# Buffer re-layout with earlier weight loads, one shared-FFN pass fewer, and an LSTM schedule that trails the block pipeline by two steps

A Trainium2 kernel in raw Bass, reviewed for correctness before it was run.

## The reference

~~~python
import numpy as np
import jax
import jax.numpy as jnp
def _softmax(x, axis=-1):
    return jax.nn.softmax(x, axis=axis)
def _gelu(x):
    return jax.nn.gelu(x, approximate=True)
def _silu(x):
    return jax.nn.silu(x)
def _sigmoid(x):
    return jax.nn.sigmoid(x)
def _layernorm(x, axis=-1, eps=1e-05):
    m = jnp.mean(x, axis=axis, keepdims=True)
    v = jnp.var(x, axis=axis, keepdims=True)
    return (x - m) / jnp.sqrt(v + eps)
def _scatter_add(tgt, idx, src, axis=0):
    return tgt.at[idx].add(src)
def _segment_sum(src, seg, n):
    return jax.ops.segment_sum(src, seg, n)
kernel_name = 'mk_adaln_ffn_d2_seqx_r4_a8d453'
def setup_inputs(seed: int=0):
    np.random.seed(seed)
    _w = jnp.asarray
    def _rec_inputs():
        import jax
        import jax.numpy as jnp
        _rk = jax.random.key(seed)
        x = -0.0002928 + 1 * jax.random.normal(jax.random.fold_in(_rk, 1), (16, 256, 256), jnp.float32)
        _lenS = 256 - jax.random.randint(jax.random.fold_in(_rk, 7), (16,), 0, max(1, 256 // 4) + 1, jnp.int32)
        _lenS2 = 256 - jax.random.randint(jax.random.fold_in(_rk, 8), (16,), 0, max(1, 256 // 4) + 1, jnp.int32)
        cond_1024 = 0.0061147 + 1.02565 * jax.random.normal(jax.random.fold_in(_rk, 11), (16, 256), jnp.float32)
        return (x, cond_1024)
    x, cond_1024 = _rec_inputs()
    def _L0_cond_setup():
        import jax, jax.numpy as jnp
        import numpy as np
        D, HS, HE, E, K = (256, 512, 256, 8, 2)
        B, T = (4, 256)
        N_SHARED = 1
        key = jax.random.key(seed)
        ks = jax.random.split(key, 9)
        g = lambda k, shape, s: jax.random.normal(k, shape, jnp.float32) * s
        return {'x': g(ks[0], (B, T, D), 1.0), 't_emb': g(ks[1], (B, D), 1.0), 'router_W': g(ks[2], (2 * D, E), 0.01), 'router_bias': jnp.zeros((E,), jnp.float32), 'w1': g(ks[3], (D, HS), 0.02), 'w3': g(ks[4], (D, HS), 0.02), 'w2': g(ks[5], (HS, D), 0.02), 'W1e': g(ks[6], (E, D, HE), 0.02), 'W2e': g(ks[7], (E, HE, D), 0.02)}
    _L0_cond_all = _L0_cond_setup()
    _L0_cond_in = {k: v for k, v in _L0_cond_all.items() if k in ('router_W', 'router_bias', 'w1', 'w3', 'w2', 'W1e', 'W2e')}
    del _L0_cond_all
    def _L0_ffn_setup():
        import jax, jax.numpy as jnp
        import numpy as np
        TOPK = 8
        BN_EPS = 1e-05
        key = jax.random.key(seed)
        ks = jax.random.split(key, 5)
        b, n, d = (2, 256, 256)
        h, nk, kd = (8, 64, 128)
        ne = nk * nk
        scale = 0.02
        return {'inputs': jax.random.normal(ks[0], (b, n, d), jnp.float32), 'gamma': jnp.ones((d,), jnp.float32), 'beta': jnp.zeros((d,), jnp.float32), 'w_q': jax.random.normal(ks[1], (2 * h * kd, d), jnp.float32) * scale, 'keys': jax.random.normal(ks[2], (h, nk, 2, kd), jnp.float32) * scale, 'key_in': jax.random.normal(ks[3], (ne, d), jnp.float32) * scale, 'key_out': jax.random.normal(ks[4], (ne, d), jnp.float32) * scale}
    _L0_ffn_all = _L0_ffn_setup()
    _L0_ffn_in = {k: v for k, v in _L0_ffn_all.items() if k in ('gamma', 'beta', 'w_q', 'keys', 'key_in', 'key_out')}
    del _L0_ffn_all
    def _L1_cond_setup():
        import jax, jax.numpy as jnp
        import numpy as np
        import math
        D = 256
        H = 256
        key = jax.random.key(seed)
        k1, k2, k3, k4 = jax.random.split(key, 4)
        x = jax.random.normal(k1, (64, 128, D), dtype=jnp.float32)
        h0 = jax.random.normal(k2, (64, H), dtype=jnp.float32)
        Wx = jax.random.normal(k3, (D, 4 * H), dtype=jnp.float32) / math.sqrt(D)
        Wh = jax.random.normal(k4, (H, 4 * H), dtype=jnp.float32) / math.sqrt(H)
        b = jnp.zeros((4 * H,), dtype=jnp.float32)
        return {'x': x, 'h0': h0, 'Wx': Wx, 'Wh': Wh, 'b': b}
    _L1_cond_all = _L1_cond_setup()
    _L1_cond_in = {k: v for k, v in _L1_cond_all.items() if k in ('Wx', 'Wh', 'b')}
    del _L1_cond_all
    def _L1_ffn_setup():
        import jax, jax.numpy as jnp
        import numpy as np
        D = 256
        H = 16
        DK = D // H
        E = 8
        DFF = 4 * D
        TOPK = 2
        EPS = 1e-05
        def _layernorm(x, g, b):
            m = jnp.mean(x, axis=-1, keepdims=True)
            v = jnp.mean(jnp.square(x - m), axis=-1, keepdims=True)
            return (x - m) * jax.lax.rsqrt(v + EPS) * g + b
        key = jax.random.key(seed)
        ks = jax.random.split(key, 16)
        s_in = 1.0 / np.sqrt(D)
        s_ff = 1.0 / np.sqrt(DFF)
        return {'x': jax.random.normal(ks[0], (2, 512, D), dtype=jnp.float32), 'ln1_g': jnp.ones((D,), jnp.float32), 'ln1_b': jnp.zeros((D,), jnp.float32), 'w_qkv': jax.random.normal(ks[1], (D, 3 * D), jnp.float32) * s_in, 'b_qkv': jnp.zeros((3 * D,), jnp.float32), 'w_o': jax.random.normal(ks[2], (D, D), jnp.float32) * s_in, 'b_o': jnp.zeros((D,), jnp.float32), 'ln2_g': jnp.ones((D,), jnp.float32), 'ln2_b': jnp.zeros((D,), jnp.float32), 'gate_w': jax.random.normal(ks[3], (D, E), jnp.float32) * s_in, 'gate_b': jnp.zeros((E,), jnp.float32), 'W1': jax.random.normal(ks[4], (E, D, DFF), jnp.float32) * s_in, 'b1': jnp.zeros((E, DFF), jnp.float32), 'W2': jax.random.normal(ks[5], (E, DFF, D), jnp.float32) * s_ff, 'b2': jnp.zeros((E, D), jnp.float32)}
    _L1_ffn_all = _L1_ffn_setup()
    _L1_ffn_in = {k: v for k, v in _L1_ffn_all.items() if k in ('ln1_g', 'ln1_b', 'w_qkv', 'b_qkv', 'w_o', 'b_o', 'ln2_g', 'ln2_b', 'gate_w', 'gate_b', 'W1', 'b1', 'W2', 'b2')}
    del _L1_ffn_all
    return {'x': x, 'cond_1024': cond_1024, 'L0_cond_router_W': _L0_cond_in['router_W'], 'L0_cond_router_bias': _L0_cond_in['router_bias'], 'L0_cond_w1': _L0_cond_in['w1'], 'L0_cond_w3': _L0_cond_in['w3'], 'L0_cond_w2': _L0_cond_in['w2'], 'L0_cond_W1e': _L0_cond_in['W1e'], 'L0_cond_W2e': _L0_cond_in['W2e'], 'L0_ffn_gamma': _L0_ffn_in['gamma'], 'L0_ffn_beta': _L0_ffn_in['beta'], 'L0_ffn_w_q': _L0_ffn_in['w_q'], 'L0_ffn_keys': _L0_ffn_in['keys'], 'L0_ffn_key_in': _L0_ffn_in['key_in'], 'L0_ffn_key_out': _L0_ffn_in['key_out'], 'L1_cond_Wx': _L1_cond_in['Wx'], 'L1_cond_Wh': _L1_cond_in['Wh'], 'L1_cond_b': _L1_cond_in['b'], 'L1_ffn_ln1_g': _L1_ffn_in['ln1_g'], 'L1_ffn_ln1_b': _L1_ffn_in['ln1_b'], 'L1_ffn_w_qkv': _L1_ffn_in['w_qkv'], 'L1_ffn_b_qkv': _L1_ffn_in['b_qkv'], 'L1_ffn_w_o': _L1_ffn_in['w_o'], 'L1_ffn_b_o': _L1_ffn_in['b_o'], 'L1_ffn_ln2_g': _L1_ffn_in['ln2_g'], 'L1_ffn_ln2_b': _L1_ffn_in['ln2_b'], 'L1_ffn_gate_w': _L1_ffn_in['gate_w'], 'L1_ffn_gate_b': _L1_ffn_in['gate_b'], 'L1_ffn_W1': _L1_ffn_in['W1'], 'L1_ffn_b1': _L1_ffn_in['b1'], 'L1_ffn_W2': _L1_ffn_in['W2'], 'L1_ffn_b2': _L1_ffn_in['b2']}
def reference(x, cond_1024, L0_cond_router_W, L0_cond_router_bias, L0_cond_w1, L0_cond_w3, L0_cond_w2, L0_cond_W1e, L0_cond_W2e, L0_ffn_gamma, L0_ffn_beta, L0_ffn_w_q, L0_ffn_keys, L0_ffn_key_in, L0_ffn_key_out, L1_cond_Wx, L1_cond_Wh, L1_cond_b, L1_ffn_ln1_g, L1_ffn_ln1_b, L1_ffn_w_qkv, L1_ffn_b_qkv, L1_ffn_w_o, L1_ffn_b_o, L1_ffn_ln2_g, L1_ffn_ln2_b, L1_ffn_gate_w, L1_ffn_gate_b, L1_ffn_W1, L1_ffn_b1, L1_ffn_W2, L1_ffn_b2):
    import jax
    import jax.numpy as jnp
    def _L0_cond_ref(x, t_emb, router_W, router_bias, w1, w3, w2, W1e, W2e):
        import jax, jax.numpy as jnp
        import numpy as np
        D, HS, HE, E, K = (256, 512, 256, 8, 2)
        B, T = (4, 256)
        N_SHARED = 1
        Bb, Tt, C = x.shape
        xf = x.reshape(-1, C)
        tf = jnp.broadcast_to(t_emb[:, None, :], (Bb, Tt, C)).reshape(-1, C)
        N = xf.shape[0]
        shared = jax.nn.silu(xf @ w1) * (xf @ w3) @ w2
        s = jax.nn.sigmoid((jnp.concatenate([xf, tf], axis=-1) @ router_W).astype(jnp.float32))
        sel_scores = s + router_bias
        _, topk_idx = jax.lax.top_k(sel_scores, K)
        s_sel = jnp.take_along_axis(s, topk_idx, axis=1)
        denom = s_sel.sum(axis=1, keepdims=True)
        gates = jnp.where(denom > 1e-09, s_sel / (denom + 1e-09), 1.0 / K).astype(x.dtype)
        combine = jnp.zeros((N, E), x.dtype).at[jnp.arange(N)[:, None], topk_idx].add(gates)
        h = jax.nn.gelu(jnp.einsum('nc,ech->enh', xf, W1e), approximate=False)
        y = jnp.einsum('enh,ehc->enc', h, W2e)
        routed = jnp.einsum('ne,enc->nc', combine, y)
        return ((shared + routed) / (N_SHARED + K)).reshape(Bb, Tt, C)
    def _L0_ffn_ref(inputs, gamma, beta, w_q, keys, key_in, key_out):
        import jax, jax.numpy as jnp
        import numpy as np
        TOPK = 8
        BN_EPS = 1e-05
        b, n, d = inputs.shape
        h, nk, _, kd = keys.shape
        k = TOPK
        x = inputs.reshape(b * n, d)
        mu = jnp.mean(x, axis=0)
        var = jnp.mean(jnp.square(x - mu), axis=0)
        xn = (x - mu) * jax.lax.rsqrt(var + BN_EPS) * gamma + beta
        q = (xn @ w_q.T).reshape(b, n, 2, h, kd).transpose(2, 0, 1, 3, 4)
        sim = jnp.einsum('pbnhd,hkpd->pbnhk', q, keys)
        s, i = jax.lax.top_k(sim, k)
        sx, sy = (s[0], s[1])
        ix, iy = (i[0], i[1])
        all_scores = (sx[..., :, None] + sy[..., None, :]).reshape(b, n, h, k * k)
        all_idx = (ix[..., :, None] * nk + iy[..., None, :]).reshape(b, n, h, k * k)
        scores, pk = jax.lax.top_k(all_scores, k)
        idx = jnp.take_along_axis(all_idx, pk, axis=-1)
        w_down = key_in[idx]
        w_up = key_out[idx]
        o = jnp.einsum('bnd,bnhkd->bnhk', inputs, w_down)
        o = jax.nn.gelu(o, approximate=False) * jax.nn.softmax(scores, axis=-1)
        return jnp.einsum('bnhk,bnhkd->bnd', o, w_up)
    def _L1_cond_ref(x, h0, Wx, Wh, b):
        import jax, jax.numpy as jnp
        import numpy as np
        import math
        D = 256
        H = 256
        Hdim = h0.shape[1]
        xW = jnp.einsum('ntd,dk->ntk', x, Wx) + b
        c0 = jnp.zeros_like(h0)
        def step(carry, xw_t):
            prev_h, prev_c = carry
            a = xw_t + prev_h @ Wh
            i = jax.nn.sigmoid(a[:, :Hdim])
            f = jax.nn.sigmoid(a[:, Hdim:2 * Hdim])
            o = jax.nn.sigmoid(a[:, 2 * Hdim:3 * Hdim])
            g = jnp.tanh(a[:, 3 * Hdim:])
            next_c = f * prev_c + i * g
            next_h = o * jnp.tanh(next_c)
            return ((next_h, next_c), next_h)
        xW_t = jnp.swapaxes(xW, 0, 1)
        _, hs = jax.lax.scan(step, (h0, c0), xW_t)
        hn = jnp.swapaxes(hs, 0, 1)
        return hn
    def _L1_ffn_ref(x, ln1_g, ln1_b, w_qkv, b_qkv, w_o, b_o, ln2_g, ln2_b, gate_w, gate_b, W1, b1, W2, b2):
        import jax, jax.numpy as jnp
        import numpy as np
        D = 256
        H = 16
        DK = D // H
        E = 8
        DFF = 4 * D
        TOPK = 2
        EPS = 1e-05
        def _layernorm(x, g, b):
            m = jnp.mean(x, axis=-1, keepdims=True)
            v = jnp.mean(jnp.square(x - m), axis=-1, keepdims=True)
            return (x - m) * jax.lax.rsqrt(v + EPS) * g + b
        B, S, _ = x.shape
        h = _layernorm(x, ln1_g, ln1_b)
        qkv = h @ w_qkv + b_qkv
        q, k, v = jnp.split(qkv, 3, axis=-1)
        q = q.reshape(B, S, H, DK)
        k = k.reshape(B, S, H, DK)
        v = v.reshape(B, S, H, DK)
        scores = jnp.einsum('bqhd,bkhd->bhqk', q, k) / np.sqrt(DK)
        attn = jax.nn.softmax(scores, axis=-1)
        o = jnp.einsum('bhqk,bkhd->bqhd', attn, v).reshape(B, S, D)
        x = x + o @ w_o + b_o
        h = _layernorm(x, ln2_g, ln2_b).reshape(B * S, D)
        logits = h @ gate_w + gate_b
        topv, topi = jax.lax.top_k(logits, TOPK)
        gw = jax.nn.softmax(topv, axis=-1)
        ew = jnp.sum(jax.nn.one_hot(topi, E, dtype=h.dtype) * gw[..., None], axis=1)
        hid = jax.nn.relu(jnp.einsum('td,edf->etf', h, W1) + b1[:, None, :])
        out_e = jnp.einsum('etf,efd->etd', hid, W2) + b2[:, None, :]
        moe = jnp.einsum('etd,te->td', out_e, ew)
        return x + moe.reshape(B, S, D)
    x = x + _L0_ffn_ref(_L0_cond_ref(x, cond_1024, L0_cond_router_W, L0_cond_router_bias, L0_cond_w1, L0_cond_w3, L0_cond_w2, L0_cond_W1e, L0_cond_W2e), L0_ffn_gamma, L0_ffn_beta, L0_ffn_w_q, L0_ffn_keys, L0_ffn_key_in, L0_ffn_key_out)
    x = x + _L1_ffn_ref(_L1_cond_ref(x, cond_1024, L1_cond_Wx, L1_cond_Wh, L1_cond_b), L1_ffn_ln1_g, L1_ffn_ln1_b, L1_ffn_w_qkv, L1_ffn_b_qkv, L1_ffn_w_o, L1_ffn_b_o, L1_ffn_ln2_g, L1_ffn_ln2_b, L1_ffn_gate_w, L1_ffn_gate_b, L1_ffn_W1, L1_ffn_b1, L1_ffn_W2, L1_ffn_b2)
    return x
_drawn_inputs = setup_inputs
def setup_inputs(seed=0):
    import zlib
    import numpy as np
    out = dict(_drawn_inputs(seed))
    spreads = {'L0_cond_router_bias': (0.0, 0.8),
     'L0_ffn_gamma': (1.0, 0.6),
     'L0_ffn_beta': (0.0, 0.8),
     'L1_cond_b': (0.0, 0.1),
     'L1_ffn_ln1_g': (1.0, 0.2),
     'L1_ffn_ln1_b': (0.0, 0.1),
     'L1_ffn_b_qkv': (0.0, 0.1),
     'L1_ffn_b_o': (0.0, 0.1),
     'L1_ffn_ln2_g': (1.0, 0.2),
     'L1_ffn_ln2_b': (0.0, 0.1),
     'L1_ffn_gate_b': (0.0, 0.1),
     'L1_ffn_b1': (0.0, 0.525),
     'L1_ffn_b2': (0.0, 0.369)}
    factors = {'L0_cond_router_W': 8.0,
     'L0_cond_w1': 8.0,
     'L0_cond_w3': 8.0,
     'L0_cond_w2': 8.0,
     'L0_cond_W1e': 8.0,
     'L0_cond_W2e': 8.0,
     'L0_ffn_w_q': 8.0,
     'L0_ffn_keys': 8.0,
     'L0_ffn_key_in': 8.0,
     'L0_ffn_key_out': 8.0}
    for name, (base, spread) in spreads.items():
        noise = np.random.default_rng([zlib.crc32(name.encode()), seed]).standard_normal(out[name].shape)
        drawn = base * np.exp(spread * noise) if base else spread * noise
        out[name] = jnp.asarray(drawn.astype(out[name].dtype))
    for name, factor in factors.items():
        out[name] = (out[name] * factor).astype(out[name].dtype)
    return out
~~~

## The kernel before

This version passed the check below.

Parts that the change does not touch are left out, as marked.

~~~python
import concourse.bass as bass
from concourse import mybir
from contextlib import ExitStack
NB, T, D = 16, 256, 256
N = NB * T
class Program:
    def __init__(self, nc, ctx):
        self.nc, self.ctx = nc, ctx
        self.q = {k: [] for k in ("tensor", "vector", "scalar", "gpsimd", "sync")}
        self.sem = {k: ctx.enter_context(nc.semaphore("s_" + k)) for k in self.q}
        self.count = {k: 0 for k in self.q}
        self.seen = {k: {} for k in self.q}
        self.nsem = 0
        self.dma_count = {}
        self.dsems = []
    def wait(self, eng, after):
        for tok in after:
            if tok is None:
                continue
            sem, v = tok
            if self.seen[eng].get(id(sem), 0) < v:
                self.seen[eng][id(sem)] = v
# ... lines 23 to 32 left out
    def new_sem(self, name):
        s = self.ctx.enter_context(self.nc.semaphore(name))
# ... lines 35 to 50 left out
class Arena:
    def __init__(self, t, words):
        self.t, self.words, self.at = t, words, 0
    def take(self, *dims, dt=None):
        n = 1
        for d in dims:
            n *= d
        half = dt is not None and mybir.dt.size(dt) == 2
        w = (n + 1) // 2 if half else n
        w = (w + 7) // 8 * 8
        v = self.t[:, self.at:self.at + w]
        self.at += w
        assert self.at <= self.words, (self.at, self.words)
        if dt is not None:
            v = v.bitcast(dt)
        v = v[:, 0:n]
        if len(dims) == 2:
# ... lines 68 to 73 left out
def build(nc, I, out, dbg=None):
    f32, f16, u32 = mybir.dt.float32, mybir.dt.float16, mybir.dt.uint32
    ALU, ACT, AX = mybir.AluOpType, mybir.ActivationFunctionType, mybir.AxisListType
    WORDS = 53200
    ctx = ExitStack()
    with ctx:
        P = Program(nc, ctx)
        arena = Arena(ctx.enter_context(nc.sbuf_tensor("arena", [128, WORDS], f32)), WORDS)
        ps = ctx.enter_context(nc.psum_tensor("ps", [128, 4096], f32))
        x1d = nc.dram_tensor("x1_scratch", [T, NB, D], f32, kind="Internal").ap()
        x2d = nc.dram_tensor("x2_scratch", [32, 128, D], f32, kind="Internal").ap()
        xsd = nc.dram_tensor("xs_scratch", [9216, D], f32, kind="Internal").ap()
        ysd = nc.dram_tensor("ys_scratch", [9216, D], f32, kind="Internal").ap()
        op, dma = P.op, P.dma
        take = arena.take
        def take_at(at, *dims, dt=None):
            keep, arena.at = arena.at, at
            v = take(*dims, dt=dt)
            arena.at = keep
            return v
# ... lines 94 to 116 left out
        def mx8(o, i, *after):
            return op("vector", lambda e: e.max(o, i), *after)
        def ix8(o, m, v, *after):
            return op("vector", lambda e: e.max_index(o, m, v), *after)
        def recip(o, i, *after):
            return op("vector", lambda e: e.reciprocal(o, i), *after)
        def load(tile, name, *after, eng="sync"):
            s = P.new_sem("l_" + name)
            return dma(eng, tile, I[name], s, *after)
# ... lines 126 to 129 left out
        ident = take(128)
        t_id = load(ident, "ident")
        iota8 = take(8)
        t_i8 = load(iota8, "iota8")
        epst = take(1)
        t_eps = op("vector", lambda e: e.memset(epst, 1e-5))
# ... lines 136 to 139 left out
        NBK = 72
        tri, ones, i72 = take(128), take(128), take(72)
        slot, g12, eid = take(2, 32, dt=u32), take(2, 32), take(72, dt=u32)
        base = arena.at
        xcT = take(2, N)
        after_a = arena.at
        xT, xtok, sh = take(2, N), take(32, 256), take(32, 256)
        zt = take_at(after_a + 16384, 2304)
        t_z = op("gpsimd", lambda e: e.memset(zt, 0.0))
        w1, w3, w2 = take(2, 512), take(2, 512), take(4, 256)
        we_at = arena.at
        W1e, W2e = take(8, 512), take(8, 512)
# ... lines 152 to 155 left out
        TL = take(8)
        sg, sl, m8, i8f = take(32, 8), take(32, 8), take(32, 8), take(32, 8)
        i8 = take(32, 8, dt=u32)
        o1, o2, oo = take(32, 8), take(32, 8), take(32, 8)
        cum, tot, pre_ = take(32, 8), take(32, 8), take(32, 8)
        cnt8, cntu, nb8, end8 = take(8), take(8, dt=u32), take(8), take(8)
        cmp_ = take(72, 8)
        sf, eidf = take(2, 32), take(72)
        dn, fl, rr = take(32), take(32), take(32)
        assert arena.at <= after_a
        arena.at = scratch
        t_r = [load(cT, "condT"), load(rW, "rW"), load(rb, "rb")]
        s_xT = [P.new_sem(f"xT{i}") for i in range(8)]
        t_xT = [dma("sync", xT[:, :, 512 * i:512 * i + 512], I["xT"][:, :, 512 * i:512 * i + 512], s_xT[i])
                for i in range(8)]
        t_w = [load(w1, "w1", t_xT[1]), load(w3, "w3"), load(w2, "w2")]
        t_tri = [load(tri, "tri"), load(i72, "iota72")]
        s_z = P.new_sem("zero")
        for i in range(8):
# ... lines 175 to 216 left out
                    P.q["gpsimd"].append(lambda e, m=m, k=k: e.indirect_dma_start(
                        xsd, bass.IndirectOffsetOnAxis(ap=slot[:, k, m:m + 1], axis=0), src[:, m], None)
                        .then_inc(s_sc, 16))
            return (s_sc, P.dma_count[id(s_sc)])
        def gather(dst, m, sem, *after):
            P.wait("gpsimd", after)
            for k in range(2):
                P.dma_count[id(sem)] += 16
                P.q["gpsimd"].append(lambda e, k=k: e.indirect_dma_start(
                    dst[:, k], None, ysd, bass.IndirectOffsetOnAxis(ap=slot[:, k, m:m + 1], axis=0)).then_inc(sem, 16))
            return (sem, P.dma_count[id(sem)])
        F = {"hs": None, "w2": None}
        t_sh = {}
        def shared(s):
            x_ = xT[:, :, 512 * s:512 * s + 512]
            for c in range(4):
                u = 2 * (c % 2)
                for w, b in ((w1, u), (w3, u + 1)):
                    for k in range(2):
                        t = mm(bank(b), w[:, k, 128 * c:128 * c + 128], x_[:, k, :], k == 0, k == 1, t_xT[s],
                               *t_w, *free[b], sig=(k == 1))
                    if b == u:
                        t_u = t
                t_si = act(silu_s, bank(u), ACT.Silu, t_u, F["hs"])
                F["hs"] = t_hs = tt(hs[:, c, :], silu_s, bank(u + 1), ALU.mult, t_si, t, F["w2"])
                free[u], free[u + 1] = (t_si,), (t_hs,)
            for j in range(4):
                b = 4 + j // 2
                for c in range(4):
                    t = mm(bank(b)[:, 256 * (j % 2):256 * (j % 2) + 256], hs[:, c, 128 * j:128 * j + 128],
                           w2[:, c, :], c == 0, c == 3, t_hs, *free[b], sig=(c == 3))
                if j % 2:
                    t_sh[s] = act(sh[:, 4 * s + j - 1:4 * s + j + 1, :], bank(b).rearrange("p (a b) -> p a b", a=2),
                                  ACT.Copy, t, t_zero)
                    free[b] = (t_sh[s],)
            F["w2"] = t
        shared(0)
        for k in range(2):
            t = mm(bank(7)[:, 0:8], cT[:, k, :], rW[:, 2 + k, :], k == 0, k == 1, *t_r, sig=(k == 1))
        t_TL = cp(TL, bank(7)[:, 0:8], t)
        free[7] = (t_TL,)
        for m in range(32):
            for k in range(2):
                t = mm(bank(6)[:, 8 * m:8 * m + 8], xT[:, k, 128 * m:128 * m + 128], rW[:, k, :], k == 0, k == 1,
                       t_xT[m // 4], sig=(m == 31 and k == 1))
        lg = bank(6)[:, 0:256].rearrange("p (a b) -> p a b", a=32)
        t = tt(sl, lg, TL.unsqueeze(1).to_broadcast([128, 32, 8]), ALU.add, t, t_TL)
        free[6] = (t,)
        t_s = act(sg, sl, ACT.Sigmoid, t)
        t = tt(sl, sg, rb.unsqueeze(1).to_broadcast([128, 32, 8]), ALU.add, t_s)
        for j in range(32):
            t1 = mx8(m8[:, j, :], sl[:, j, :], t)
        for j in range(32):
            t1 = ix8(i8[:, j, :], m8[:, j, :], sl[:, j, :], t1)
        t = cp(i8f, i8, t1)
        io = iota8.unsqueeze(1).to_broadcast([128, 32, 8])
        for k, o_ in enumerate((o1, o2)):
            t1 = tt(o_, i8f[:, :, k:k + 1].to_broadcast([128, 32, 8]), io, ALU.is_equal, t, t_i8)
            t1 = tt(oo, o_, sg, ALU.mult, t1)
            t1 = red(g12[:, k], oo, ALU.add, t1)
        t_sv = t1
        t_slot, t_eid = assign(o1, o2, oo, cum, tot, pre_, cnt8, cntu, nb8, end8, cmp_, sf, eidf, t_sv)
        t = tt(dn, g12[:, 0], g12[:, 1], ALU.add, t_eid)
        t = ts(fl, dn, 1e-9, None, ALU.is_gt, None, t)
        t = ts(rr, dn, 1e-9, None, ALU.add, None, t)
        t = recip(rr, rr, t)
        t = tt(rr, rr, fl, ALU.mult, t)
        t = ts(fl, fl, -0.5, 0.5, ALU.mult, ALU.add, t)
        t = tt(g12, g12, rr.unsqueeze(1).to_broadcast([128, 2, 32]), ALU.mult, t)
        t_g12 = tt(g12, g12, fl.unsqueeze(1).to_broadcast([128, 2, 32]), ALU.add, t)
        t_sc = scatter("scatter0", xtok, t_slot, t_zero, t_tok)
        for s in range(5):
            shared(s)
        NX = 8
        Wa1, Wa2 = [take(2, 256) for _ in range(2)], [take(2, 256) for _ in range(2)]
# ... lines 292 to 296 left out
        A = {"xs": {}, "xsr": [None] * NX, "w1": {}, "w2": {}, "w1r": [None, None], "w2r": [None, None],
# ... lines 298 to 315 left out
        def a_copy2(n):
            i = n % 2
            A["w2"][n] = op("vector", lambda e: e.tensor_copy(Wa2[i].rearrange("p a b -> p (a b)").unsqueeze(1),
                                                              W2e[:, bass.ds(a_reg[n], 1)]), A["w2r"][i])
        def a_up(n):
# ... lines 321 to 329 left out
        def a_down(n):
            i = n % 2
            for c in range(2):
                t = mm(bank(4 + i)[:, 0:256], hid[i][:, c], Wa2[i][:, c], c == 0, c == 1, A["hid"][n], A["w2"][n], *free[4 + i],
                       sig=(c == 1))
            A["w2r"][i] = A["hidr"][i] = t
# ... lines 336 to 354 left out
                a_load(n + 7)
        t_ys = list(A["y"])
        arena.at = after_a + 8192
        ya = [take(2, 256) for _ in range(16)]
        assert arena.at == after_a + 16384
        arena.at = we_at
        ya += [take(2, 256) for _ in range(16)]
        assert arena.at == we_at + 8192
        arena.at = WORDS - 256
        st = take(2, 8, 6)
        s_g = [P.new_sem(f"ag{i}") for i in range(8)]
        t_y = {}
        for m in range(32):
            t_y[m // 4] = gather(ya[m], m, s_g[m // 4], *t_ys)
        stats = []
        def combine(s):
            for m in range(4 * s, 4 * s + 4):
                t = stt(sh[:, m], ya[m][:, 0], g12[:, 0, m:m + 1], sh[:, m], ALU.mult, ALU.add, t_sh[s], t_y[s], t_g12)
                t = stt(sh[:, m], ya[m][:, 1], g12[:, 1, m:m + 1], sh[:, m], ALU.mult, ALU.add, t)
            while stats:
                c_, s_, o_, t_ = stats.pop(0)
                F["bn"] = op("vector", lambda e, c_=c_, s_=s_, o_=o_: e.bn_stats(st[:, c_, s_, :], o_), t_)
            for c in range(2):
                b = 6 + c
                for j in range(4):
                    t1 = tr(bank(b)[:, 128 * j:128 * j + 128], sh[:, 4 * s + j, 128 * c:128 * c + 128], t, *free[b],
                            sig=(j == 3))
                o = xcT[:, c, 512 * s:512 * s + 512]
                t_x = act(o, bank(b), ACT.Copy, t1, scale=1.0 / 3.0)
                free[b] = (t_x,)
                stats.append((c, s, o, t_x))
        shared(5)
        shared(6)
        combine(0)
        combine(1)
        shared(7)
        for s in range(2, 8):
            combine(s)
        for c_, s_, o_, t_ in stats:
            t_bn = op("vector", lambda e, c_=c_, s_=s_, o_=o_: e.bn_stats(st[:, c_, s_, :], o_), t_)
        mv0 = take(2, 2)
        for c in range(2):
            t = op("vector", lambda e, c=c: e.bn_aggr(mv0[:, c, :], st[:, c].rearrange("p a b -> p (a b)")), t_bn)
        barrier()
        arena.at = after_a
        ga = take(2)
        ba = take(2)
        gb = [load(ga, "gamma"), load(ba, "beta")]
        mv = take(2, 2)
        t = cp(mv, mv0, t)
        a_, b_ = take(2), take(2)
        t = act(a_, mv[:, :, 1], ACT.Sqrt, t, t_eps, bias=epst)
        t = recip(a_, a_, t)
        t = tt(a_, a_, ga, ALU.mult, t, *gb)
        t = tt(b_, mv[:, :, 0], a_, ALU.mult, t)
        t_ab = tt(b_, ba, b_, ALU.subtract, t)
        if dbg:
            s = P.new_sem("dbg0")
            dma("sync", dbg["xcT"], xcT, s)
        if dbg and dbg.get('upto') == 1:
            return finish()
        bf16 = mybir.dt.bfloat16
        Kc = take(2, 1024)
        Wx = take(2, 1024)
        W3 = take(3, 2, 1024, dt=bf16)
        lb = take(8)
        h0 = take(2, 16)
        mark = arena.at
        wq, kT, Wh = take(16, 256), take(16, 64), take(2, 1024)
        wr_ = take(2, 1024)
        t_k = [load(wq, "wq"), load(kT, "keysT")]
        t_wx = [load(Wx, "Wx"), load(Wh, "Wh"), load(lb, "lb"), load(h0, "h0T")]
        for c in range(2):
            for g in range(16):
                b = 2 * c + g // 8
                t = mm(bank(b)[:, 64 * (g % 8):64 * (g % 8) + 64], wq[:, g, 128 * c:128 * c + 128], kT[:, g, :],
                       True, True, *t_k, sig=(g % 8 == 7))
                if g % 8 == 7:
                    t_Kc = cp(Kc[:, c, 512 * (g // 8):512 * (g // 8) + 512], bank(b), t)
        t = ts(Wx[:, :, 768:1024], Wx[:, :, 768:1024], 2.0, None, ALU.mult, None, *t_wx)
        t = ts(lb[:, 6:8], lb[:, 6:8], 2.0, None, ALU.mult, None, t)
        t = ts(Wh[:, :, 0:768], Wh[:, :, 0:768], 0.5, None, ALU.mult, None, t)
        t = cp(W3[:, 0], Wh, t)
        t = tt(wr_, Wh, W3[:, 0], ALU.subtract, t)
        t = cp(W3[:, 1], wr_, t)
        t_W3 = tt(W3[:, 2], wr_, W3[:, 1], ALU.subtract, t)
        t_h0 = ts(h0, h0, 2.0, None, ALU.mult, None, t)
        barrier()
        arena.at = mark
        kin, kout = take(2, 32, 128), take(32, 256)
        t_kin, t_kout = load(kin, "kinT"), load(kout, "kout")
        iot = take(32, 64, dt=f16)
        t_iot = load(iot, "iota32")
        G = take(32, 128)
        X = take(128, 64, dt=f16)
        Y12 = take(2, 32, 64, dt=f16)
        xn = take(2, 128)
        S8, I8, I8f = take(16, 8), take(16, 8, dt=u32), take(16, 8)
        pr = take(8, 8, 8)
        sc, pk = take(8, 8), take(8, 8, dt=u32)
        ab, abf = take(2, 64, dt=u32), take(2, 64)
        eq = take(64, 8)
        ixy = take(2, 64)
        ge, es, ss = take(64), take(8, 8), take(8)
        Z = take(3, 2, 64)
        R3 = take(3, 64)
        xh16 = take(4, 64, dt=f16)
        xl16, wv = take(64, dt=f16), take(2, 64, dt=f16)
        xr = take(2, 256)
        x1 = take(2, 256)
        xW = take(2, 8, 8, 16)
        cst, gt, pre = take(2, 16), take(2, 8, 16), take(8, 16)
        m1, m2, th, hr = take(2, 16), take(2, 16), take(2, 16), take(2, 16)
        h3 = take(2, 2, 3, 16, dt=bf16)
        s_xr = [P.new_sem(f"xr{i}") for i in range(2)]
        s_x1 = [P.new_sem(f"x1{i}") for i in range(2)]
        t_c = op("vector", lambda e: e.memset(cst, 0.0))
        barrier()
        free = [()] * 8
        V = {"X_read": None, "G": [None] * 16, "out": [None] * 16, "xW": [None, None], "xW_read": [None, None],
             "xr": {}, "x1s": [None, None], "x1_read": [None, None]}
        NBLK = 32
        def gdense(blk, jp):
            b = 2 + jp % 2
            for i in range(2):
                for k in range(2):
                    t = mm(bank(b)[:, 128 * i:128 * i + 128], kin[:, k, 2 * jp + i, :], xcT[:, k, 128 * blk:128 * blk + 128],
                           k == 0, k == 1, t_kin, *free[b], sig=(i == 1 and k == 1))
            V["G"][jp] = act(G[:, 2 * jp:2 * jp + 2, :], bank(b)[:, 0:256].rearrange("p (a b) -> p a b", a=2), ACT.Gelu,
                             t, V["out"][jp])
            free[b] = (V["G"][jp],)
        def sim_xn(blk):
            n0 = 128 * blk
            for c in range(2):
                V["xn"] = act(xn[:, c, :], xcT[:, c, n0:n0 + 128], ACT.Identity, t_ab, V.get("xn_read"),
                              bias=b_[:, c:c + 1], scale=a_[:, c:c + 1])
        def sim_mm(h):
            for k in range(2):
                t = mm(bank(h), xn[:, k, :], Kc[:, k, 512 * h:512 * h + 512], k == 0, k == 1, V["xn"], t_Kc,
                       *free[h], sig=(k == 1))
            V["xn_read"] = V["sim"] = t
        def topk(blk):
            t1 = V["sim"]
            for g in range(16):
                t1 = mx8(S8[:, g, :], ps[:, 64 * g:64 * g + 64], V["sim"])
                if g % 4 == 3:
                    yield 0.5
            for g in range(16):
                t2 = ix8(I8[:, g, :], S8[:, g, :], ps[:, 64 * g:64 * g + 64], t1)
                if g % 4 == 3:
                    yield 0.5
            t1 = t2
            free[0] = free[1] = (t1,)
            t = cp(I8f, I8, t1)
            t1 = tt(pr, S8[:, 0:8, :].unsqueeze(3).to_broadcast([128, 8, 8, 8]),
                    S8[:, 8:16, :].unsqueeze(2).to_broadcast([128, 8, 8, 8]), ALU.add, t)
            yield 0.5
            prf = pr.rearrange("p a b c -> p a (b c)")
            for h in range(8):
                t1 = mx8(sc[:, h, :], prf[:, h, :], t1)
# ... lines 515 to 525 left out
            io = iota8.unsqueeze(1).to_broadcast([128, 64, 8])
            eqh = eq.rearrange("p (h r) a -> p h r a", h=8)
            for q in range(2):
                t1 = tt(eq, abf[:, q].unsqueeze(2).to_broadcast([128, 64, 8]), io, ALU.is_equal, t1)
                t1 = tt(eqh, eqh, I8f[:, 8 * q:8 * q + 8, :].unsqueeze(2).to_broadcast([128, 8, 8, 8]), ALU.mult, t1)
                t1 = red(ixy[:, q], eq, ALU.add, t1)
                yield 1
            t1 = ts(ge, ixy[:, 1], 32.0, None, ALU.is_ge, None, t1)
# ... lines 534 to 555 left out
        def xbuild():
            for i in range(4):
                t3 = tt(X[:, 32 * i:32 * i + 32, :], iot, xh16[:, i].unsqueeze(1).to_broadcast([128, 32, 64]),
                        ALU.is_equal, V["sp"], t_iot, V["X_read"])
                yield 1
            t3 = tt(Y12[:, 1], iot, xl16.unsqueeze(1).to_broadcast([128, 32, 64]), ALU.is_equal, V["sp"])
            yield 1
            for i in range(2):
                t3 = tt(Y12[:, i], Y12[:, 1], wv[:, i].unsqueeze(1).to_broadcast([128, 32, 64]), ALU.mult, t3)
                yield 1
            V["X"] = t3
        def wgroup(n):
# ... lines 568 to 570 left out
            for q in range(16):
                tk = 16 * r + q
                for i in range(2):
                    t = mm(bank(b)[:, 32 * q:32 * q + 32], X[p0:p0 + 64, :, tk], Y12[p0:p0 + 64, i, :, tk],
                           i == 0, i == 1, V["X"], *free[b], sig=(q == 15 and i == 1))
            gv = G[:, :, 64 * gI + 16 * r:64 * gI + 16 * r + 16]
# ... lines 577 to 579 left out
        def outmm(jp):
            for j in (2 * jp, 2 * jp + 1):
                t = mm(bank(7)[:, 0:256], G[:, j, :], kout[:, j, :], j == 0, j == 31, V["A"], t_kout, *free[7],
                       sig=(j % 2 == 1))
            V["out"][jp] = t
        def x1_add(blk):
# ... lines 586 to 588 left out
            V["x1s"][bb] = dma("sync", x1d[8 * blk:8 * blk + 8].rearrange("t b d -> (t b) d"), x1[:, bb], s_x1[bb], t_x1)
            if blk + 2 < NBLK:
                V["xr"][blk + 2] = dma("sync", xr[:, bb, :], I["xtb"][blk + 2], s_xr[bb], t_x1)
            V["x1"] = t_x1
        def x1_tr(blk):
            bb, n0 = blk % 2, 128 * blk
            for c in range(2):
# ... lines 596 to 598 left out
            free[7] = (V["x1"], V["x1T"])
        def xw(blk, hb):
            n0 = 128 * blk
            for c in range(4):
                for k in range(2):
                    t = mm(bank(7)[:, 128 * c:128 * c + 128], Wx[:, k, 512 * hb + 128 * c:512 * hb + 128 * c + 128],
                           xcT[:, k, n0:n0 + 128], k == 0, k == 1, V["x1T"], *free[7], sig=(k == 1 and c == 3))
            o = xW[:, blk % 2, :, 4 * hb:4 * hb + 4, :]
            t = tt(o, bank(7).rearrange("p (c t b) -> p t c b", c=4, b=16),
                   lb[:, 4 * hb:4 * hb + 4].unsqueeze(1).unsqueeze(3).to_broadcast([128, 8, 4, 16]), ALU.add, t,
                   V["xW_read"][blk % 2])
            free[7] = (t,)
            V["xW"][blk % 2] = t
        L = {"h": None, "c": t_c}
        def split_h(src, n, after):
# ... lines 614 to 617 left out
            L["h3"] = tt(h3[:, n, :, 2], hr, h3[:, n, :, 1], ALU.subtract, t2)
        split_h(h0, 0, t_h0)
        def step(t_):
            n = t_ % 2
            blk = t_ // 8
            o = bank(6)[:, 0:384].rearrange("p (c s) -> p c s", c=8)
            for w in range(3):
                for c in range(8):
                    for k in range(2):
                        mm(o[:, c, 16 * w:48], W3[:, w, k, 128 * c:128 * c + 128],
                           h3[:, n, k, 0:3 - w, :].rearrange("p a b -> p (a b)"), (w, c, k) == (0, 0, 0), False, L["h3"],
                           *free[6])
            t = mm(o[:, :, 0:16], ident, xW[:, blk % 2, t_ % 8], False, True, V["xW"][blk % 2], t_id, sig=True)
            if t_ % 8 == 7:
                V["xW_read"][blk % 2] = t
            t = red(pre, bank(6)[:, 0:384].rearrange("p (c s b) -> p c b s", c=8, s=3),
# ... lines 634 to 640 left out
            t3 = act(th, cst, ACT.Tanh, t1, scale=0.5)
            ho = xcT[:, :, 16 * t_:16 * t_ + 16]
            n1 = (t_ + 1) % 2
            L["h1"] = stt(h3[:, n1, :, 0], g[:, 4:6], 1.0, th, ALU.add, ALU.mult, t3)
            t4 = stt(ho, g[:, 4:6], 1.0, th, ALU.add, ALU.mult, t3, V["xW"][blk % 2])
            t4 = tt(hr, ho, h3[:, n1, :, 0], ALU.subtract, t4, L["h1"])
            t5 = cp(h3[:, n1, :, 1], hr, t4)
            L["h3"] = tt(h3[:, n1, :, 2], hr, h3[:, n1, :, 1], ALU.subtract, t5)
        def drive(gen, steps, total):
            at, every = 0.0, total / max(1, len(steps))
            steps = list(steps)
            for w in gen:
                at += w
                while steps and at >= every:
                    at -= every
                    step(steps.pop(0))
            for s_ in steps:
                step(s_)
        def run(gen):
            for _ in gen:
# ... lines 661 to 670 left out
        run(xbuild())
        def iteration(blk):
            more, past = blk + 1 < NBLK, blk > 0
            tk = topk(blk + 1) if more else iter(())
            xb = xbuild() if more else iter(())
            if past:
                x1_add(blk - 1)
            if more:
                sim_xn(blk + 1)
            for n in range(8):
                wgroup(n)
                yield 0.9
                if more and n < 2:
                    sim_mm(n)
                    yield 1.7
                if past and n == 1:
                    x1_tr(blk - 1)
                if past and n in (3, 5):
                    xw(blk - 1, n // 4)
                    yield 1.8
                if 2 <= n <= 5:
                    next(tk, None)
                    next(tk, None)
            for jp in range(16):
                outmm(jp)
                if more:
                    gdense(blk + 1, jp)
                    next(tk, None)
                    next(tk, None)
                    if jp == ZAT:
                        run(tk)
                        ztrans()
                    if jp > ZAT:
                        next(xb, None)
                        next(xb, None)
                yield 1.74 if more else 0.9
            run(xb)
        ZAT = 9
        for blk in range(NBLK):
            drive(iteration(blk), range(8 * blk - 16, 8 * blk - 8) if blk > 1 else [], 42)
        x1_add(NBLK - 1)
        for t_ in range(8 * NBLK - 16, 8 * NBLK - 8):
            step(t_)
            if t_ % 8 == 1:
                x1_tr(NBLK - 1)
            if t_ % 8 in (3, 5):
                xw(NBLK - 1, t_ % 8 // 4)
        for t_ in range(8 * NBLK - 8, 8 * NBLK):
            step(t_)
        t_x1s = list(V["x1s"])
        barrier()
        if dbg:
            dma("sync", dbg["hT"], xcT, P.new_sem("dbg1"))
        if dbg and dbg.get('upto') == 3:
            return finish()
        arena.at = after_a
        hall = take(32, 256)
        lnp = take(4, 2)
        qkv_at = arena.at
        wqkv, wo = take(2, 768), take(2, 256)
        bqk, msk = take(4), take(8)
        bv, bo = take(256), take(256)
        t_l = [load(lnp, "ln"), load(wqkv, "wqkv"), load(wo, "wo"), load(bqk, "bqk"), load(msk, "mask"), load(bv, "bv"),
               load(bo, "bo")]
        gw, gb_ = take(2, 8), take(8)
        t_g = [load(gw, "gate_w"), load(gb_, "gate_b")]
        lgt = take(32, 8)
        stt6, mv1, rstd = take(32, 6), take(32, 2), take(32)
        free = [()] * 8
        hT = xcT.rearrange("p c (t b) -> p c t b", b=16)
        for m in range(32):
            q, thf = m // 2, m % 2
            b = m % 4
            for c in range(2):
                t = tr(bank(b)[:, 128 * c:128 * c + 128], hT[:, c, 128 * thf:128 * thf + 128, q], *free[b],
                       sig=(c == 1))
            t = act(hall[:, m], bank(b)[:, 0:256], ACT.Copy, t, scale=0.5)
            free[b] = (t,)
            t = op("vector", lambda e, m=m: e.bn_stats(stt6[:, m], hall[:, m]), t)
            t = op("vector", lambda e, m=m: e.bn_aggr(mv1[:, m], stt6[:, m]), t)
        t = act(rstd, mv1[:, :, 1], ACT.Sqrt, t, t_eps, bias=epst)
        t_rstd = recip(rstd, rstd, t)
        barrier()
        arena_m = arena.at
# ... lines 755 to 759 left out
        NP = 4
        Pp = [take(2, 256) for _ in range(NP)]
        PT = [take(4, 128) for _ in range(NP)]
# ... lines 763 to 767 left out
        NXB = 4
# ... lines 769 to 773 left out
        R = {k: None for k in ("xh", "h1T", "kT", "on", "oT", "h2")}
        Q = {"q": [None, None], "k": [None, None], "v": [None, None], "S": [None, None], "PV": [None, None],
             "rs": [None, None]}
        def pre(sq):
# ... lines 778 to 792 left out
            for c in (2, 3, 0, 1):
# ... lines 794 to 796 left out
                if c < 2:
                    t = ts(qT[i][:, c], bank(0)[:, 0:256], bqk[:, c:c + 1], 0.25, ALU.add, ALU.mult, t, Q["S"][i])
                else:
                    t = act(kT_[:, c - 2], bank(0)[:, 0:256], ACT.Identity, t, R["kT"], bias=bqk[:, c:c + 1])
                    t_k = t
                free[0] = (t,)
                yield
            Q["q"][i] = t
            for h in range(16):
                t = op("gpsimd", lambda e, h=h: e.tensor_scalar(kM[i][:, h], kT_[:, h // 8], msk[:, h % 8:h % 8 + 1], None,
                                                                ALU.mult), t_k, Q["S"][i])
            Q["k"][i] = R["kT"] = t
            for j in range(2):
                for k in range(2):
# ... lines 811 to 883 left out
        def scores(n):
# ... lines 885 to 890 left out
            nm_ = nm[n % NP]
            t1 = red(nm_, bank(b).rearrange("p (a b) -> p a b", a=2), ALU.max, t, t_e.get(n - NP), neg=True)
            for hh in range(2):
                t2 = act(Pp[n % NP][:, hh], bank(b)[:, 256 * hh:256 * hh + 256], ACT.Exp, t1, t_tr.get(n - NP),
# ... lines 895 to 920 left out
        NU = 16 * 16
        gp, gq = iter(()), iter(())
        for n in range(NU + 3):
            if n < NU:
                if n % 16 == 0:
                    for _ in gp:
                        pass
                    gp = pre(n // 16 + 1) if n // 16 < 15 else iter(())
                scores(n)
            if 2 <= n < NU + 2:
# ... lines 931 to 946 left out
        if dbg and dbg.get('upto') == 4:
            return finish()
        Wr1, Wr2 = take_at(arena_m, 8, 2048), take_at(arena_m + 16384, 8, 2048)
        s_w = [P.new_sem(f"ew{i}") for i in range(2)]
        for e in range(8):
# ... lines 952 to 954 left out
        b1 = take(8, 8)
        t_g = [load(b1, "b1", eng="scalar")]
        assert arena.at <= qkv_at + 2048
        arena.at = base
        mm8, ii8, ii8f = take(32, 8), take(32, 8, dt=u32), take(32, 8)
        o1, o2, oo = take(32, 8), take(32, 8), take(32, 8)
        dd = take(32)
        cum, tot, pre_ = take(32, 8), take(32, 8), take(32, 8)
        cnt8, cntu, nb8, end8 = take(8), take(8, dt=u32), take(8), take(8)
        cmp_ = take(72, 8)
        sf = take(2, 32)
        eidf = take(72)
        assert arena.at <= after_a
        free = [()] * 8
        t = t_lg
# ... lines 970 to 989 left out
        Wb1, Wb2 = [take(2, 1024) for _ in range(2)], [take(8, 256) for _ in range(2)]
        assert arena.at <= after_a
        arena.at = after_a
        NX = 4
        xs = [take(256) for _ in range(NX)]
# ... lines 995 to 998 left out
        b2r = take(8, 256)
        assert arena.at <= after_a + 8192
        t_b2 = load(b2r, "b2")
        s_xs = [P.new_sem(f"xs{i}") for i in range(NX)]
        s_y = [P.new_sem(f"y{i}") for i in range(NX)]
        free = [()] * 8
        E = {"xs": {}, "xsr": [None] * NX, "w1": {}, "w2": {}, "w1r": [None, None], "w2r": [None, None], "br": [(), ()],
# ... lines 1006 to 1017 left out
        def copy2(n):
            i = n % 2
            def second(e):
                r = e.value_load(eid[0:1, n:n + 1], min_val=0, max_val=7)
                return e.activation(Wb2[i].rearrange("p a b -> p (a b)").unsqueeze(1), Wr2[:, bass.ds(r, 1)], ACT.Copy)
            E["w2"][n] = op("scalar", second, t_w2, t_eid, E["w2r"][i])
        def head(n):
            i = n % 2
# ... lines 1026 to 1033 left out
        def up(n):
            i = n % 2
            for f in range(8):
# ... lines 1037 to 1041 left out
                if f == 3:
                    for g in range(4):
                        t1 = ts(hid[i][:, g], bank(b)[:, 128 * g:128 * g + 128], bb1[i][:, g:g + 1], 0.0, ALU.add, ALU.max,
                                t, E["hidr"][i])
                    free[b] = (t1,)
# ... lines 1047 to 1054 left out
        def down(n):
            i = n % 2
            o = bank(6 + i)[:, 0:256]
            for f in range(8):
                t = mm(o, hid[i][:, f], Wb2[i][:, f], f == 0, f == 7, *E["hid"][n], E["w2"][n], *free[6 + i], sig=(f == 7))
            E["w2r"][i] = E["hidr"][i] = t
            t = op("vector", lambda e: e.tensor_tensor(yb[n % NX].unsqueeze(1), o.unsqueeze(1), b2r[:, bass.ds(reg[n], 1)],
# ... lines 1062 to 1087 left out
        for g in range(8):
            t_x2[g] = dma("sync", arena.t[:, arena_m + 16384 + 1024 * g:arena_m + 17408 + 1024 * g]
                          .rearrange("p (a b) -> p a b", a=4), x2d[4 * g:4 * g + 4].rearrange("m p d -> p m d"), s_x2[g],
                          E["w2"][NBK - 1])
        for g in range(8):
            for m in range(4 * g, 4 * g + 4):
# ... lines 1094 to 1099 left out
def layout(i):
# ... lines 1101 to 1108 left out
    d = {
        "xT": kp(np.ascontiguousarray(x.transpose(2, 1, 0)).reshape(256, N), 2),
        "xtb": np.ascontiguousarray(x.transpose(1, 0, 2)).reshape(32, 128, 256),
        "condT": np.ascontiguousarray(np.tile(cT, (1, 1, 8))),
        "h0T": cT,
        "rW": kp(i["L0_cond_router_W"], 4),
        "rb": rep(i["L0_cond_router_bias"]),
        "w1": kp(i["L0_cond_w1"], 2), "w3": kp(i["L0_cond_w3"], 2), "w2": kp(i["L0_cond_w2"], 4),
        "W1e": np.ascontiguousarray(i["L0_cond_W1e"].reshape(8, 2, 128, 256).transpose(2, 0, 1, 3)),
        "W2e": np.ascontiguousarray(i["L0_cond_W2e"].reshape(8, 2, 128, 256).transpose(2, 0, 1, 3)),
        "gamma": np.ascontiguousarray(i["L0_ffn_gamma"].reshape(2, 128).T),
        "beta": np.ascontiguousarray(i["L0_ffn_beta"].reshape(2, 128).T),
        "wq": kp(i["L0_ffn_w_q"], 16),
        "keysT": np.ascontiguousarray(i["L0_ffn_keys"].transpose(3, 2, 0, 1).reshape(128, 16, 64)),
        "kinT": np.ascontiguousarray(i["L0_ffn_key_in"].reshape(128, 32, 2, 128).transpose(3, 2, 1, 0)),
# ... lines 1124 to 1139 left out
        "iota72": np.tile(np.arange(72, dtype=np.float32), (128, 1)),
        "iota8": np.tile(np.arange(8, dtype=np.float32), (128, 1)),
# ... lines 1142 to 1145 left out
def kernel(**inputs):
# ... lines 1147 to 1151 left out
    for name, a in layout({k: np.asarray(v) for k, v in inputs.items()}).items():
        a = np.ascontiguousarray(a)
        arrays[f"in_{name}"] = a
        ins[name] = nc.dram_tensor(f"in_{name}", a.shape, mybir.dt.from_np(a.dtype), kind="ExternalInput").ap()
    out = nc.dram_tensor("out_0", (NB, T, D), mybir.dt.float32, kind="ExternalOutput").ap()
# ... lines 1157 to 1160 left out
~~~

## The change

The change shortens the first three phases. It drops a shared-expert pass over slice 0 that the later loop performs anyway. It loads `wq`, `kT` and `Wh` into the dead `xT` space during the combine, and starts the `kin`/`kout` loads right after the barrier by placing long-lived tensors at the top of the arena. The LSTM steps move closer to the blocks that feed them: iteration `blk` now runs the steps ending at `8 * blk - LAG`, so only ten steps remain after the loop instead of sixteen.

~~~diff
--- before.py
+++ after.py
@@ -249,9 +249,8 @@
                     t_sh[s] = act(sh[:, 4 * s + j - 1:4 * s + j + 1, :], bank(b).rearrange("p (a b) -> p a b", a=2),
                                   ACT.Copy, t, t_zero)
                     free[b] = (t_sh[s],)
             F["w2"] = t
-        shared(0)
         for k in range(2):
             t = mm(bank(7)[:, 0:8], cT[:, k, :], rW[:, 2 + k, :], k == 0, k == 1, *t_r, sig=(k == 1))
         t_TL = cp(TL, bank(7)[:, 0:8], t)
         free[7] = (t_TL,)
@@ -387,17 +386,23 @@
         shared(6)
         combine(0)
         combine(1)
         shared(7)
+        wq, kT, Wh = take_at(after_a, 16, 256), take_at(after_a + 4096, 16, 64), take_at(after_a + 5120, 2, 1024)
+        t_k = [load(wq, "wq", F["w2"]), load(kT, "keysT")]
+        t_wh = load(Wh, "Wh")
         for s in range(2, 8):
             combine(s)
         for c_, s_, o_, t_ in stats:
             t_bn = op("vector", lambda e, c_=c_, s_=s_, o_=o_: e.bn_stats(st[:, c_, s_, :], o_), t_)
         mv0 = take(2, 2)
         for c in range(2):
             t = op("vector", lambda e, c=c: e.bn_aggr(mv0[:, c, :], st[:, c].rearrange("p a b -> p (a b)")), t_bn)
         barrier()
-        arena.at = after_a
+        kin, kout = take_at(after_a + 8192, 32 * 2 * 128).rearrange("p (k j d) -> p k j d", k=2, j=32), \
+            take_at(after_a + 16384, 32, 256)
+        t_kin, t_kout = load(kin, "kinT"), load(kout, "kout")
+        arena.at = WORDS - 7360
         ga = take(2)
         ba = take(2)
         gb = [load(ga, "gamma"), load(ba, "beta")]
         mv = take(2, 2)
@@ -418,13 +423,10 @@
         Wx = take(2, 1024)
         W3 = take(3, 2, 1024, dt=bf16)
         lb = take(8)
         h0 = take(2, 16)
-        mark = arena.at
-        wq, kT, Wh = take(16, 256), take(16, 64), take(2, 1024)
-        wr_ = take(2, 1024)
-        t_k = [load(wq, "wq"), load(kT, "keysT")]
-        t_wx = [load(Wx, "Wx"), load(Wh, "Wh"), load(lb, "lb"), load(h0, "h0T")]
+        wr_ = take_at(after_a + 24576, 2, 1024)
+        t_wx = [load(Wx, "Wx"), t_wh, load(lb, "lb"), load(h0, "h0T")]
         for c in range(2):
             for g in range(16):
                 b = 2 * c + g // 8
                 t = mm(bank(b)[:, 64 * (g % 8):64 * (g % 8) + 64], wq[:, g, 128 * c:128 * c + 128], kT[:, g, :],
@@ -439,22 +441,21 @@
         t = cp(W3[:, 1], wr_, t)
         t_W3 = tt(W3[:, 2], wr_, W3[:, 1], ALU.subtract, t)
         t_h0 = ts(h0, h0, 2.0, None, ALU.mult, None, t)
         barrier()
-        arena.at = mark
-        kin, kout = take(2, 32, 128), take(32, 256)
-        t_kin, t_kout = load(kin, "kinT"), load(kout, "kout")
+        arena.at = after_a
         iot = take(32, 64, dt=f16)
         t_iot = load(iot, "iota32")
         G = take(32, 128)
+        Y12 = take(2, 32, 64, dt=f16)
+        pr, eq = take(8, 8, 8), take(64, 8)
+        assert arena.at == after_a + 8192
+        arena.at = after_a + 24576
         X = take(128, 64, dt=f16)
-        Y12 = take(2, 32, 64, dt=f16)
         xn = take(2, 128)
         S8, I8, I8f = take(16, 8), take(16, 8, dt=u32), take(16, 8)
-        pr = take(8, 8, 8)
         sc, pk = take(8, 8), take(8, 8, dt=u32)
         ab, abf = take(2, 64, dt=u32), take(2, 64)
-        eq = take(64, 8)
         ixy = take(2, 64)
         ge, es, ss = take(64), take(8, 8), take(8)
         Z = take(3, 2, 64)
         R3 = take(3, 64)
@@ -465,8 +466,9 @@
         xW = take(2, 8, 8, 16)
         cst, gt, pre = take(2, 16), take(2, 8, 16), take(8, 16)
         m1, m2, th, hr = take(2, 16), take(2, 16), take(2, 16), take(2, 16)
         h3 = take(2, 2, 3, 16, dt=bf16)
+        assert arena.at <= WORDS - 7360
         s_xr = [P.new_sem(f"xr{i}") for i in range(2)]
         s_x1 = [P.new_sem(f"x1{i}") for i in range(2)]
         t_c = op("vector", lambda e: e.memset(cst, 0.0))
         barrier()
@@ -704,19 +706,16 @@
                         next(xb, None)
                         next(xb, None)
                 yield 1.74 if more else 0.9
             run(xb)
-        ZAT = 9
+        ZAT, LAG = 9, 2
         for blk in range(NBLK):
-            drive(iteration(blk), range(8 * blk - 16, 8 * blk - 8) if blk > 1 else [], 42)
+            drive(iteration(blk), range(max(0, 8 * blk - 8 - LAG), 8 * blk - LAG) if blk else [], 42 if blk < NBLK - 1 else 25)
         x1_add(NBLK - 1)
-        for t_ in range(8 * NBLK - 16, 8 * NBLK - 8):
-            step(t_)
-            if t_ % 8 == 1:
-                x1_tr(NBLK - 1)
-            if t_ % 8 in (3, 5):
-                xw(NBLK - 1, t_ % 8 // 4)
-        for t_ in range(8 * NBLK - 8, 8 * NBLK):
+        x1_tr(NBLK - 1)
+        xw(NBLK - 1, 0)
+        xw(NBLK - 1, 1)
+        for t_ in range(8 * NBLK - 8 - LAG, 8 * NBLK):
             step(t_)
         t_x1s = list(V["x1s"])
         barrier()
         if dbg:
~~~

## The check

The check is the build for the chip, then a run in the instruction-level simulator with its race detector on. The run must end, and the outputs must be finite and agree with the reference within bounds. The ways it can end:

A. it passes
B. a data race: two accesses to the same memory (SBUF, PSUM or DRAM) that nothing orders, a PSUM bank conflict among them
C. a semaphore race: a wait that different increments can meet, or an increment or clear that is not ordered with a wait and can change what the wait sees
D. deadlock or hang: instructions wait on each other for ever, whether the build finds the cycle, the simulator stops, or the run times out
E. NaN or inf turns up in an output or on the way
F. wrong values: finite, but they differ from the reference by more than the check allows
G. a read of memory that was never written or still holds another tile's data, or an access out of bounds
H. the build refuses the kernel: no space, an operand or instruction that the hardware rules do not allow, or a check of the builder such as low-precision accumulation
I. the chip stops the program with an error

## The review, before the run

**LSTM schedule (least trusted).** `step(t_)` reads `xW[:, blk % 2, t_ % 8]` and overwrites `xcT[:, :, 16 * t_:16 * t_ + 16]`. Both are guarded by `V["xW"][blk % 2]`, the token left by the latest `xw`. Emission must therefore place `xw(b, 0)` and `xw(b, 1)` before any step of block b. The old code kept a whole iteration between them; now `drive`'s arithmetic has to keep the order.

- **blk 2 to 30:** 8 steps, `every` = 42/8 = 5.25.
  - The yields reach 6.1 at n=2 (first step) and 5.35 at n=5 (second step). Both steps belong to block blk-2.
  - `xw(blk - 1, 1)` follows. The third step, the first of block blk-1, comes at jp=0. Safe.
- **blk 31:** `every` = 3.125. Steps 238 and 239 come at n=3 and n=4, `xw(30, 1)` at n=5, and step 240 at n=6. Safe.
- **Tail:** `xw(31, *)` precedes steps 246 to 255. Safe.
- **blk 1:** `range(max(0, -2), 6)` holds only six steps, all of block 0, so `every` = 42/6 = 7.
  - The yields are 0.9, 1.7, 0.9, 1.7, 0.9, 0.9. In doubles they sum to 7.000000000000001 at n=3's first yield, so `at >= every` holds.
  - `step(0)` is emitted there, before `xw(0, 0)` and `xw(0, 1)`. Had rounding gone the other way it would follow the 1.8 yield, still ahead of `xw(0, 1)`.

The `max(0, ...)` removes exactly the two filler steps that LAG relies on. Two things follow:

1. `V["xW"][0]` is still None, so `step(0)`'s identity matmul does not wait and reads stale `xW`. That space lies at about `after_a + 31784`, inside the earlier `ya` gathers, so it is finite but wrong. The later `xW` write is ordered behind this read, because its matmul follows on TensorE; the PSUM page of the Trainium skill says matmuls complete in program order.
2. `stt(ho, ..., t3, V["xW"][blk % 2])` on VectorE writes `xcT[:, :, 0:16]` without its guard. Next in the TensorE queue, `xw(0, 0)` reads `xcT[:, k, 0:128]`, waiting only on `V["x1T"]` and `free[7]`, which hold `x1_add` and `x1_tr` tokens. Neither side waits for the other, so this is an unordered write and read of 16 columns. The race detector should meet it long before outputs are compared.

**Early loads into xT.** `wq`, `kT` and `Wh` take `after_a` to +7168. The last reader of `xT` is `shared(7)`. `load(wq, "wq", F["w2"])` waits for its final matmul, and the other two loads follow in the same sync queue. Safe.

**kin/kout.** They replace `xtok`/`ya` (+8192) and `sh` (+16384) after the barrier. The rearranged shape matches `kinT`, (128, 2, 32, 128). Safe.

**Top region.** It starts at 45840 and needs 7248 words, ending at 53088 of 53200. `W3` overlaps `st` and `mv0` at 52944 to 53048. `cp(mv, mv0)` comes first, and VectorE then waits on a ScalarE result derived from it. Safe.

**Low region.** 1024 + 4096 + 2048 + 512 + 512 = 8192, so the equality assert holds. `wq`, `kT` and `Wh` are dead after the second barrier.

**X region.** It uses 9896 words from +24576, ending near 43300, below 45840. `wr_` shares space with `X` across a barrier. Safe.

**Removed `shared(0)`.** The loop `for s in range(5)` still runs it, and every consumer names its own tokens. Safe.

**xW reuse.** `V["xW_read"]` is set at the last step of block b, one iteration before `xw(b + 2)`. Safe.

**Semaphores and deadlock.** No new semaphores, and all waits point backwards in emission order, so no cycle. If the detector missed the race, the wrong first LSTM state would fail the comparison.

A 2%, B 78%, C 1%, D 1%, E 2%, F 12%, G 3%, H 1%, I 0%.

Forecast: B.

## The result

The version failed with a data race.

~~~text
RaceCondition: Single-core race (core 0)
WRITE(arena) without proper synchronization with prior op READ(arena) which is PE instruction #1616, but this WRITE is only synchronized with PE instructions through #1609.
Prior Instruction I-2103 :  PE Matmult out=[dt.float32@ps_set+3968:[[4096, 128], [1, 128]]] in=[dt.float32@arena_set+672:[[53200, 128], [1, 128]], dt.float32@arena_set+48312:[[53200, 128], [1, 128]]] start_tensor_calc=True stop_tensor_calc=False tile_size=(128, 128) tile_position=(0, 0) 
Current Instruction I-35576 : DVE TensorScalarPtr out=[dt.float32@arena_set+672:[[53200, 128], [4096, 2], [1, 16]]] in=[dt.float32@arena_set+42792:[[53200, 128], [1, 32]], 1, dt.float32@arena_set+43176:[[53200, 128], [1, 32]]] op0=AluOpType.add reverse0=False op1=AluOpType.mult reverse1=False apply_transpose=False is_tensor_scalar_addr=False is_scalar_tensor_tensor=True is_tensor_tensor_scan=False negate_second_output=False  update:S[s_vector]++1
~~~

## The repair

A later version passed the same check. Against the failing version:

~~~diff
--- before.py
+++ after.py
@@ -614,18 +614,20 @@
         L = {"h": None, "c": t_c}
         def split_h(src, n, after):
             t = cp(h3[:, n, :, 0], src, after)
             L["h1"] = t
             t = tt(hr, src, h3[:, n, :, 0], ALU.subtract, t)
             t2 = cp(h3[:, n, :, 1], hr, t)
             L["h3"] = tt(h3[:, n, :, 2], hr, h3[:, n, :, 1], ALU.subtract, t2)
         split_h(h0, 0, t_h0)
         def step(t_):
+            if t_ < 0:
+                return
             n = t_ % 2
             blk = t_ // 8
             o = bank(6)[:, 0:384].rearrange("p (c s) -> p c s", c=8)
             for w in range(3):
                 for c in range(8):
                     for k in range(2):
                         mm(o[:, c, 16 * w:48], W3[:, w, k, 128 * c:128 * c + 128],
                            h3[:, n, k, 0:3 - w, :].rearrange("p a b -> p (a b)"), (w, c, k) == (0, 0, 0), False, L["h3"],
                            *free[6])
@@ -703,19 +705,19 @@
                         run(tk)
                         ztrans()
                     if jp > ZAT:
                         next(xb, None)
                         next(xb, None)
                 yield 1.74 if more else 0.9
             run(xb)
         ZAT, LAG = 9, 2
         for blk in range(NBLK):
-            drive(iteration(blk), range(max(0, 8 * blk - 8 - LAG), 8 * blk - LAG) if blk else [], 42 if blk < NBLK - 1 else 25)
+            drive(iteration(blk), range(8 * blk - 8 - LAG, 8 * blk - LAG) if blk else [], 42 if blk < NBLK - 1 else 25)
         x1_add(NBLK - 1)
         x1_tr(NBLK - 1)
         xw(NBLK - 1, 0)
         xw(NBLK - 1, 1)
         for t_ in range(8 * NBLK - 8 - LAG, 8 * NBLK):
             step(t_)
         t_x1s = list(V["x1s"])
         barrier()
         if dbg:
~~~

## Which parts matter

Each of these was run through the same check:

- only the part of the repair at lines 623 to 623 (from `n = t_ % 2`) of the failing version: failed with a data race, as before
- only the part of the repair at lines 712 to 712 (from `drive(iteration(blk), range(max(0, 8 * blk - 8 - LAG), 8 * blk - LAG) `) of the failing version: was refused by the build ("AssertionError: scalar_tensor_tensor free size mismatch: AP[0] has 0 elements per partition, AP[1] has 32 elements per partition /   line 50, in emit: start(body) /   line 47, in body: f(e)")

## Why

**What the message names.** Counting the `take` calls gives 672 words before `xcT`: 128 + 8 + 8 + 128 + 128 + 72 + 64 + 64 + 72. So `arena_set+672` is the first column of `xcT`.

- **The read.** `Wx` starts at 45840 + 5·8 + 2048 = 47928, and 48312 is 384 words further on. `ps_set+3968` is bank 7 plus 384. With `start_tensor_calc=True` this is `xw(0, 0)` with c=3, k=0, reading `xcT[:, 0, 0:128]`.
- **The write.** Counting from `after_a + 24576` puts `th` at 43176 and `gt` + 64 at 42792. The output `[[4096, 2], [1, 16]]` at 672 is `xcT[:, :, 0:16]`. This is `stt(ho, g[:, 4:6], 1.0, th, ALU.add, ALU.mult, t3, V["xW"][blk % 2])` in `step(0)`.

**Why they meet.** For `blk = 1`, `range(max(0, 8 * blk - 8 - LAG), 8 * blk - LAG)` is `range(0, 6)`. That is six steps, so `every` = 42/6 = 7. The yields 0.9, 1.7, 0.9, 1.7, 0.9, 0.9 reach 7.000000000000001 in doubles at the first yield of n=3. There `drive` emits `step(0)`, and only afterwards does the generator reach `xw(blk - 1, n // 4)`.

`V["xW"][0]` is still None, and `wait` skips None. So `stt(ho, ...)` has no wait on the matmuls of `xw(0, 0)`. Those matmuls wait on `V["x1T"]` and `free[7]`, neither of which is a token of `step(0)`.

The instruction numbers agree. c=3, k=0 is the seventh matmul of `xw(0, 0)`. If #1616 is the seventh, the first is #1610, and #1609 is the matmul just before. In this emission order that is the closing `ident` matmul of `step(0)`, which the write does depend on.

**The same cause has a second effect.** That `ident` matmul reads `xW[:, 0, 0]` before any `xw` has filled it. The run stopped at the race, so the effect on the output is not run.

**The repair.** Line 712 becomes `range(8 * blk - 8 - LAG, 8 * blk - LAG)`. For `blk = 1` this is `range(-2, 6)`, eight entries, with `every` = 5.25.

- Entry -2 falls at 6.1, at n=2.
- Entry -1 falls at 5.35, at n=5, just before `xw(0, 1)`.
- `step(0)` falls at jp=0, where the sum is 5.44, after both `xw` calls.

`V["xW"][0]` is then a real token. Both the matmul and the write of `step(0)` wait on it, and it follows the `xw` matmuls. This cures the order, and the stale read with it; it does not merely silence the detector.

The guard `if t_ < 0: return` turns the two fillers into nothing. The runs of parts show that neither part passes alone. The guard alone failed with the same kind of race, because the clipped range never yields a negative step. The range alone was refused by the build with `AP[0] has 0 elements per partition`. The slice for t_ = -1 is `-16:0`, which fits an empty operand; which negative step raised the refusal is not shown.

**What did not need changing.** The moved buffers, the early loads of `wq`, `kT`, `Wh`, `kin` and `kout`, the removed `shared(0)`, `LAG = 2`, the totals 42 and 25 and the shortened tail all stand unchanged in the version that passed.

**Not settled.** The runs do not show whether the failing version would also have failed the comparison, or whether other pairs raced behind the first one reported.

## On a chip

Yes, there would be harm on a chip, though chiefly through the stale read beside the reported race: the Trainium skill's page "PSUM — Partial Sum Buffer" says matmuls complete in program order, so `step(0)` would add whatever lies in `xW` before `xw(0, 0)` has produced its input. The reported overlap itself can only alter the columns for t=0 of `xW`, which by the code no later step reads before `xw(2, 0)` and `xw(2, 1)` refill that slot. This rests on that page and the code; no chip run is shown.

## The review in hindsight

The review named the fault and chose the right letter. The deciding step was to run `drive`'s arithmetic separately for each kind of `blk` instead of trusting the eight-step case. That showed that "`range(max(0, -2), 6)` holds only six steps", so `every` becomes 7 rather than 5.25.

It then followed the consequence through both queues. The token was None, so `stt(ho, ...)` lost its guard, and `xw(0, 0)` waited only on the tokens of `x1_add` and `x1_tr`. The tool message names exactly that write and a read in that call.

It also worked out the double rounding and what would follow if it went the other way. The gap between #1609 and #1616 fits its placement of `step(0)` directly before `xw(0, 0)`. Its remark that the wrong first state would fail the comparison is not run.

## What to carry to other kernels

When work is spread over a loop by a ratio such as total divided by count, recompute the positions for the first and last trips, where clipping changes the count. A `max(0, ...)` that drops leading entries of such a list need not leave the others in place; here it moved `step(0)` ahead of its producer. Where a wait helper skips None, a consumer emitted before its producer loses its ordering without any error from the helper, so check that the token exists, and is the one its own producer left, when the consumer is emitted. If empty entries are kept to hold the spacing, the body must also skip them: here each half of the repair failed alone.
